# A change to a kernel

A Trainium2 kernel in Tile. Each change is traced through the code before it is run; then its result is given, and at the end why.

## The inputs

From the reference program:

~~~python
kernel_name = 'mk_adj_resnorm_d2_adj_512_70ba11'
def setup_inputs(seed: int = 0):
    np.random.seed(seed)
    _w = jnp.asarray
    def _rec_inputs():
        import jax
        import jax.numpy as jnp
        _gk = jax.random.key(seed)
        x = -0.0005207 + 1.001 * jax.random.normal(jax.random.fold_in(_gk, 1), (64, 256, 512), jnp.float32)
        _a = jax.random.bernoulli(jax.random.fold_in(_gk, 2), 0.0625, (64, 256, 256))
        _a = jnp.logical_or(_a, jnp.eye(256, dtype=bool))
        _af = _a.astype(jnp.float32)
        adj = _af
        _nm = jnp.ones((64, 256), dtype=bool)
        nodemask = _nm
        return x, adj, nodemask
    x, adj, nodemask = _rec_inputs()
    def _L0_gnn_setup():
        import jax, jax.numpy as jnp
        import numpy as np
        N = 4096
        F_IN = 512
        UNITS = 64
        HEADS = 8
        NEG_BIG = -10000000000.0
        key = jax.random.key(seed)
        ks = jax.random.split(key, 7)
        X = jax.random.normal(ks[0], (1, N, F_IN), dtype=jnp.float32)
        A = (jax.random.uniform(ks[1], (1, N, N)) < 0.008).astype(jnp.float32)
        A = jnp.maximum(A, jnp.eye(N, dtype=jnp.float32)[None])
        glorot = lambda k, shp: jax.random.uniform(k, shp, jnp.float32, -1.0, 1.0) * jnp.sqrt(6.0 / (shp[-2] + shp[-1]))
        W = glorot(ks[2], (HEADS, F_IN, UNITS))
        b = jnp.zeros((HEADS, UNITS), dtype=jnp.float32)
        a_self = glorot(ks[3], (HEADS, UNITS, 1))[..., 0]
        a_neigh = glorot(ks[4], (HEADS, UNITS, 1))[..., 0]
        return {'X': X, 'A': A, 'W': W, 'b': b, 'a_self': a_self, 'a_neigh': a_neigh}
    _L0_gnn_all = _L0_gnn_setup()
    _L0_gnn_in = {k: v for k, v in _L0_gnn_all.items() if k in ('W', 'b', 'a_self', 'a_neigh', )}
    del _L0_gnn_all
    def _L1_gnn_setup():
        import jax, jax.numpy as jnp
        import numpy as np
        HEADS = 8
        DIM_HEAD = 64
        LA = 0.33
        LD = 0.33
        LG = 0.33
        key = jax.random.key(seed)
        ks = jax.random.split(key, 6)
        B, N, D = (4, 1024, 512)
        inner = HEADS * DIM_HEAD
        x = jax.random.normal(ks[0], (B, N, D), jnp.float32)
        mask = jax.random.uniform(ks[1], (B, N)) < 0.9
        adjacency_mat = (jax.random.uniform(ks[2], (B, N, N)) < 0.05).astype(jnp.float32)
        distance_mat = jax.random.uniform(ks[3], (B, N, N), jnp.float32) * 5.0
        W_qkv = jax.random.normal(ks[4], (D, inner * 3), jnp.float32) * 0.02
        W_out = jax.random.normal(ks[5], (inner, D), jnp.float32) * 0.02
        b_out = jnp.zeros((D,), jnp.float32)
        return {'x': x, 'mask': mask, 'adjacency_mat': adjacency_mat, 'distance_mat': distance_mat, 'W_qkv': W_qkv, 'W_out': W_out, 'b_out': b_out}
    _L1_gnn_all = _L1_gnn_setup()
    _L1_gnn_in = {k: v for k, v in _L1_gnn_all.items() if k in ('W_qkv', 'W_out', 'b_out', )}
    del _L1_gnn_all
    return {
        "x": x,
        "adj": adj,
        "nodemask": nodemask,
        "L0_gnn_W": _L0_gnn_in["W"],
        "L0_gnn_b": _L0_gnn_in["b"],
        "L0_gnn_a_self": _L0_gnn_in["a_self"],
        "L0_gnn_a_neigh": _L0_gnn_in["a_neigh"],
        "L1_gnn_W_qkv": _L1_gnn_in["W_qkv"],
        "L1_gnn_W_out": _L1_gnn_in["W_out"],
        "L1_gnn_b_out": _L1_gnn_in["b_out"],
    }
~~~

## The kernel

This version passes the check below. Parts that the changes do not touch are left out, as marked.

~~~python
from contextlib import ExitStack
import concourse.bass as bass
import concourse.tile as tile
from concourse import mybir
from concourse.masks import make_identity
from concourse._compat import with_exitstack
FT = mybir.dt.float32
BF = mybir.dt.bfloat16
U8 = mybir.dt.uint8
AF = mybir.ActivationFunctionType
ALU = mybir.AluOpType
AX = mybir.AxisListType
@with_exitstack
def kernel_body(
    ctx: ExitStack,
    tc: tile.TileContext,
    x: bass.AP,
    adj: bass.AP,
    nodemask: bass.AP,
    w0: bass.AP,
    b0: bass.AP,
    a_self: bass.AP,
# ... lines 23 to 27 left out
):
    nc = tc.nc
    P = 128
    NB, N, F = x.shape
    H, _, U = w0.shape
    T = N // P
    C = F // P
    HG = H // 2
    UA = U + 1
    UX = U + 2
    NEG = 1e10
    HIDE = 2.0**100
    TINY = 1e-30
    LA = 0.33
    L_BOTH = 0.33
    EPS = 1e-5
    consts = ctx.enter_context(tc.tile_pool(name="consts", bufs=1))
    io = ctx.enter_context(tc.tile_pool(name="io", bufs=3))
    work = ctx.enter_context(tc.tile_pool(name="work", bufs=2))
    small = ctx.enter_context(tc.tile_pool(name="small", bufs=4))
    dram = ctx.enter_context(
        tc.tile_pool(name="dram", bufs=3, space=bass.MemoryType.DRAM)
    )
    psum = ctx.enter_context(
        tc.tile_pool(name="psum", bufs=2, space=bass.MemoryType.PSUM)
    )
    def ps_tile(shape, name):
        return psum.tile(shape, FT, tag="mm", name=name, bufs=4)
    matmul = nc.tensor.matmul
    def transpose(dst, src):
        nc.tensor.transpose(dst, src, ident[: src.shape[0], : src.shape[0]])
    traced, last = set(), {}
    def in_order():
        new = []
        for ins in reversed(nc.cur_bb.bb.instructions):
            if ins.name in traced:
                break
            traced.add(ins.name)
            new.append(ins)
        for ins in reversed(new):
            if ins.engine in last:
                tc.add_manual_dep(
                    ins,
                    last[ins.engine],
                    mybir.DependencyInfo(
                        mybir.DependencyClass.NoSync, mybir.DependencyReason.DATA
                    ),
                    reason="order of the source",
                )
            last[ins.engine] = ins.name
    X, XB, ADJB, MROW = {}, {}, {}, {}
    B = 32
    Q = P // B
    def load_blocks(dst, src):
        for q in range(Q):
            nc.sync.dma_start(
                dst[q * B : (q + 1) * B],
                src.rearrange("(k r) (c q s) -> q r c k s", r=B, q=Q, s=B)[q],
            )
    def transpose_blocks(dst, src):
        nc.vector.transpose(
            dst.rearrange("p c n -> p (c n)"), src.rearrange("p c k s -> p (c k s)")
        )
    def load(b):
        XB[b] = io.tile([P, C, N // B, B], FT, tag="xb", name=f"xb_{b}", bufs=1)
        load_blocks(XB[b], x[b])
    def load_adj(b):
        ADJB[b] = io.tile([P, T, N // B, B], FT, tag="adj", name=f"adj_{b}", bufs=1)
        load_blocks(ADJB[b], adj[b])
        MROW[b] = io.tile([P, N], U8, tag="mask", name=f"mask_{b}", bufs=4)
        nc.sync.dma_start(MROW[b], nodemask[b].partition_broadcast(P))
    def load_rows(b):
        X[b] = io.tile([P, T, F], FT, tag="x", name=f"x_{b}", bufs=1)
        nc.sync.dma_start(X[b], x[b].rearrange("(t p) f -> p t f", p=P))
    mask_sb = io.tile([NB, N], U8, tag="mask", name="mask_sb", bufs=4)
    nc.sync.dma_start(mask_sb, nodemask)
    X[0] = io.tile([P, T, F], FT, tag="x", name="x_0", bufs=1)
# ... lines 105 to 107 left out
    wf_sb = consts.tile([P, 7, C2, HG, UX], FT, name="wf_sb")
    wf12 = work.tile([P, C2, HG, UX], FT, tag="p", name="wf12", bufs=4)
    wf = [[wf_sb[:, 0], wf12], [wf_sb[:, 1], wf_sb[:, 2]]]
    def load_wf(engine, g):
        for c in range(C):
            engine.dma_start(
                wf[c // C2][g][:, c % C2, :, :U],
                w0[g * HG : (g + 1) * HG, c * P : (c + 1) * P, :].rearrange("h p u -> p h u"),
            )
    load_wf(nc.scalar, 0)
    a_bc = io.tile([P, 2, H, U], FT, tag="x1", name="a_bc", bufs=3)
# ... lines 119 to 124 left out
    acol = small.tile([P, 2, HG], FT, tag="acol", name="acol", bufs=1)
    for k, a in enumerate((a_self, a_neigh)):
        nc.sync.dma_start(acol[:, k, :], a.rearrange("(g r) u -> (r u) g", r=2))
    a2 = consts.tile([P, HG, 2, 2], FT, name="a2")
    nc.vector.memset(a2, 0.0)
    b0_bc = consts.tile([P, H, UX], FT, name="b0_bc")
# ... lines 131 to 135 left out
    wqk_sb = consts.tile([P, 7, C2, F], FT, name="wqk_sb")
    wv_sb = consts.tile([P, 7, C2, F2], FT, name="wv_sb")
    bo_bc = consts.tile([P, F], FT, name="bo_bc")
    wo_sb = consts.tile([P, C, F], FT, name="wo_sb")
    ident = consts.tile([P, P], FT, name="ident")
    make_identity(nc, ident)
    sel = work.tile([H, H + 1, P], FT, tag="rb", name="sel", bufs=1)
# ... lines 143 to 146 left out
    eps = consts.tile([P, 1], FT, name="eps")
    nc.vector.memset(eps, EPS)
    neg = consts.tile([P, 1], FT, name="neg")
    nc.vector.memset(neg, -NEG)
    ones = consts.tile([P, P // 4], FT, name="ones")
    nc.vector.memset(ones, 1.0 / LA)
    mhalf = consts.tile([P, T], FT, name="mhalf")
    nc.vector.memset(mhalf, -0.5)
    maskf = work.tile([NB, N], FT, tag="adjT", name="maskf", bufs=1)
    nc.vector.tensor_copy(maskf, mask_sb)
    pm = ps_tile([P, T, NB], "pm")
    for t in range(T):
        transpose(pm[:, t, :], maskf[:, t * P : (t + 1) * P])
    hide = consts.tile([P, T, NB], FT, name="hide")
    nc.vector.tensor_scalar(hide, pm, -1.0, HIDE, op0=ALU.add, op1=ALU.mult)
    m33 = consts.tile([P, T, NB], FT, name="m33")
    nc.vector.tensor_scalar_mul(m33, pm, L_BOTH)
    maskz = io.tile([NB, N], FT, tag="hb", name="maskz", bufs=1)
    nc.vector.transpose(maskz, maskf)
    def right_factors(w, w12):
        w11, w21, w22, m1, m2, m3, m4 = (w[:, i] for i in range(7))
        nc.vector.tensor_add(m3, w22, w12)
        nc.vector.tensor_sub(m2, m3, w11)
        nc.vector.tensor_sub(m1, w11, w12)
        nc.vector.tensor_sub(m4, w21, m2)
    rowmask = consts.tile([P, NB // B, N // B, B], FT, name="rowmask")
    def load_rowmask():
        for g in range(NB // B):
            for k in range(Q):
                nc.sync.dma_start(
                    rowmask[k * B : (k + 1) * B, g].rearrange("p i b -> p (i b)"),
                    maskz[g * B : (g + 1) * B, :],
                )
    def load_weights1():
        wk1 = work.tile([P, C2, F], FT, tag="p", name="wk1", bufs=4)
        wv12 = work.tile([P, C2, F2], FT, tag="both", name="wv12", bufs=4)
        parts = w_qkv.rearrange("(k c p) (h s u) -> s k c p h u", k=2, p=P, s=3, u=U)
        def get(dst, s, k, heads=slice(0, H)):
            for c in range(C2):
                nc.sync.dma_start(
                    dst[:, c].rearrange("p (h u) -> p h u", u=U), parts[s, k, c][:, heads]
                )
# ... lines 189 to 196 left out
        def combine(part):
            q1, q2, s1, s2, s3, s4, k2 = (wqk_sb[:, i] for i in range(7))
            if part == 0:
                nc.vector.tensor_add(s1, wk1, k2)
                nc.vector.tensor_sub(s2, s1, q1)
            elif part == 1:
                nc.vector.tensor_sub(s3, q1, wk1)
            elif part == 2:
                nc.vector.tensor_sub(s4, q2, s2)
            else:
                right_factors(wv_sb, wv12)
            in_order()
# ... lines 209 to 211 left out
    def left_factors(sums, hT):
        t1, t2, t3, t4 = (sums[:, i] for i in range(4))
        nc.vector.tensor_sub(t1, hT[:, k1, n2], hT[:, k1, n1])
        nc.vector.tensor_sub(t2, hT[:, k2, n2], t1)
        nc.vector.tensor_sub(t3, hT[:, k2, n2], hT[:, k1, n2])
        nc.vector.tensor_sub(t4, hT[:, k2, n1], t2)
    BANK = dict(p1="chain", p6="chain", p7="chain", p4="chain", p2="alone", p5="pair", p3="pair")
    FIRST = ("p1", "p2", "p5")
    COPIES = dict(p1=11, p6=12, p7=22, p4=21)
    ADDED = {11: "alone", 22: "pair", 12: "pair"}
    def seven(name, shape, matmuls, out):
        banks = {}
        def product(p):
            if p in FIRST:
                banks[BANK[p]] = ps_tile(shape, f"{name}_{p}")
            dst = banks[BANK[p]]
            todo = matmuls(p, dst)
# ... lines 229 to 239 left out
        def add(i):
            nc.vector.tensor_add(out[i], banks[ADDED[i]], out[i])
        return product, add
    def seven_rows(name, hT, sums, w, shape, out):
        left = dict(
            p1=hT[:, k1, n1],
            p2=hT[:, k2, n1],
            p6=sums[:, 1],
            p5=sums[:, 2],
            p7=sums[:, 0],
            p3=sums[:, 3],
            p4=hT[:, k2, n2],
        )
        right = dict(p1=0, p2=1, p6=4, p5=3, p7=5, p3=2, p4=6)
        return seven(
            name,
            shape,
            lambda p, d: [(d, left[p][:, c], w[:, right[p], c]) for c in range(C2)],
            out,
        )
    class LayerNorm:
        def __init__(self, src, b, what):
            self.src = src
            self.sums, self.nmean, self.rstd, self.shift = (
                small.tile([P, T], FT, tag=name, name=f"{name}_{what}_{b}")
                for name in ("sums", "nmean", "rstd", "shift")
            )
        def mean(self, ts=slice(0, T)):
            nc.gpsimd.tensor_scalar_mul(self.nmean[:, ts], self.sums[:, ts], -1.0 / F)
        def squares(self, ts=slice(0, T)):
            for t in range(ts.start, ts.stop):
                junk = small.tile([P, F], BF, tag="junk", name="junk", bufs=1)
                nc.scalar.activation(
                    junk,
                    self.src[:, t, :],
                    AF.Square,
                    bias=self.nmean[:, t : t + 1],
                    accum_out=self.rstd[:, t : t + 1],
                )
            rstd = self.rstd[:, ts]
            nc.gpsimd.tensor_scalar(
                rstd, rstd, 1.0 / F, EPS, op0=ALU.mult, op1=ALU.add
            )
            nc.gpsimd.tensor_tensor(rstd, rstd, mhalf[:, ts], op=ALU.pow)
            nc.gpsimd.tensor_mul(self.shift[:, ts], self.nmean[:, ts], rstd)
        def apply(self, ts=slice(0, T)):
            for t in range(ts.start, ts.stop):
                nc.scalar.activation(
                    self.src[:, t, :],
                    self.src[:, t, :],
                    AF.Identity,
                    bias=self.shift[:, t : t + 1],
                    scale=self.rstd[:, t : t + 1],
                )
    V0, GB, CCOL, AT, CT = {}, {}, {}, {}, {}
    WA = {}
    def attention_vectors(g, step):
        if step == 0:
            pw = ps_tile([P, C, P], f"pw_{g}")
            for c in range(C):
                for r in range(2):
                    matmul(
                        pw[r * U : (r + 1) * U, c, :],
                        wf[c // C2][g // 2][:, c % C2, 2 * (g % 2) + r, :U],
                        ident,
                        start=True,
                        stop=True,
                    )
            wT = WA[g] = work.tile([P, C, P], FT, tag="both", name=f"wT_{g}", bufs=4)
            nc.scalar.copy(wT, pw)
        if step == 1:
            if g == 0:
                for r in range(2):
                    rows = slice(r * U, (r + 1) * U)
                    nc.vector.tensor_copy(
                        a2[rows, :, r, :].rearrange("p g s -> p s g"), acol[rows]
                    )
            if g < 2:
                pwa = psum.tile([P, C, 4], FT, tag="sc", name=f"pwa_{g}", bufs=2)
            else:
                pwa = ps_tile([P, C, 4], f"pwa_{g}")
            WA[g, "logits"] = pwa
            for c in range(C):
                matmul(pwa[:, c, :], WA[g][:, c, :], a2[:, g], start=True, stop=True)
        if step == 2:
            pwa = WA[g, "logits"]
            for k in range(2):
                nc.vector.tensor_copy(
                    wf[k][g // 2][:, :, 2 * (g % 2) : 2 * (g % 2) + 2, U:],
                    pwa[:, k * C2 : (k + 1) * C2, :].rearrange("p c (r s) -> p c r s", r=2),
                )
        in_order()
    XT, XC = {}, {}
    def turned(b):
        def transposes():
            XT[b] = work.tile([P, C, N], FT, tag="xT", name=f"xT_{b}")
            transpose_blocks(XT[b], XB[b])
        def sums():
            XC[b] = work.tile([P, 4, C2, P], FT, tag="xC", name=f"xC_{b}", bufs=1)
            left_factors(XC[b], XT[b])
        return dict(xT=transposes, xC=sums)
    def proj0(b):
        if b == 0:
            XT[b] = work.tile([P, C, N], FT, tag="xT", name=f"xT_{b}")
        xT, xC = XT[b], XC.get(b)
        V0[b] = work.tile([P, T, H, UX], FT, tag="v0", name=f"v0_{b}", bufs=1)
        if b > 1:
            gb = work.tile([P, H, N + 1], FT, tag="gb", name=f"gb_{b}", bufs=1)
            GB[b] = [gb[:, h, :N] for h in range(H)]
        CCOL[b] = small.tile([P, T, H], FT, tag="ccol", name=f"ccol_{b}", bufs=2)
        pa = work.tile([P, T, N], FT, tag="adjT", name=f"adjT_{b}", bufs=1)
        FAR = {}
        def far():
            AT[b] = work.tile([P, T, N], FT, tag="at", name=f"at_{b}", bufs=1)
            FAR[0] = work.tile([P, T, N], FT, tag="far", name=f"far_{b}", bufs=1)
            nc.scalar.activation(FAR[0], pa, AF.Exp, scale=-1.0)
            nc.scalar.activation(AT[b], pa, AF.Exp, bias=neg, scale=NEG)
            mrow = small.tile([P, N], FT, tag="mf", name=f"mf_{b}", bufs=1)
            nc.scalar.copy(mrow, MROW[b])
            FAR[1] = mrow
        def shared():
            mrow = FAR[1]
            CT[b] = work.tile([P, T, N], FT, tag="ct", name=f"ct_{b}", bufs=3)
            nc.vector.tensor_add(CT[b], pa, FAR[0])
            for j in range(T):
                nc.vector.scalar_tensor_tensor(
                    CT[b][:, j, :],
                    CT[b][:, j, :],
                    m33[:, j, b : b + 1],
                    mrow,
                    op0=ALU.mult,
                    op1=ALU.mult,
                )
            even = work.tile([P, N], FT, tag="far", name=f"even_{b}", bufs=1)
            nc.vector.tensor_scalar(
                even, mrow, -LA / N, LA / N, op0=ALU.mult, op1=ALU.add
            )
            nc.vector.tensor_add(
                CT[b], CT[b], even.unsqueeze(1).to_broadcast([P, T, N])
            )
        def from_rows():
            for t in range(T):
                pt = ps_tile([P, C, P], f"pt_{b}_{t}")
                for c in range(C):
                    transpose(pt[:, c, :], X[b][:, t, c * P : (c + 1) * P])
                nc.scalar.copy(xT[:, :, t * P : (t + 1) * P], pt)
        def rows():
            pr = ps_tile([H, 2, N], f"pr_{b}")
            for s in range(2):
                for t in range(T):
                    transpose(pr[:, s, t * P : (t + 1) * P], V0[b][:, t, :, U + s])
            grow = small.tile([H, N + 1], FT, tag="grow", name=f"grow_{b}", bufs=1)
            nb = small.tile([H, 1], FT, tag="nb", name=f"nb_{b}", bufs=2)
            nc.vector.tensor_reduce(grow[:, N : N + 1], pr[:, 1, :], AX.X, ALU.max)
            nc.vector.tensor_scalar_mul(nb, grow[:, N : N + 1], -0.8)
            ROW.update(logits=pr, rows=grow, shift=nb)
        def broadcast():
            grow = ROW["rows"]
            nc.scalar.activation(
                grow[:, :N], ROW["logits"][:, 0, :], AF.Exp, bias=ROW["shift"], scale=-0.8
            )
            nc.vector.tensor_scalar(
                grow[:, :N], grow[:, :N], 1.0, TINY, op0=ALU.min, op1=ALU.max
            )
            gs = dram.tile([H, N + 1], FT, tag="gs", name=f"gs_{b}")
# ... lines 405 to 409 left out
        ROW = {}
        def maxima():
            ps = ps_tile([H, 2, N], f"pr_{b}")
            for s in range(2):
                for t in range(T):
                    transpose(ps[:, s, t * P : (t + 1) * P], V0[b][:, t, :, U + s])
            grow = small.tile([H, N + 1], FT, tag="grow", name=f"grow_{b}", bufs=1)
            nb = small.tile([H, 1], FT, tag="nb", name=f"nb_{b}", bufs=2)
# ... lines 418 to 420 left out
            diag = small.tile([H, H], FT, tag="diag", name=f"diag_{b}", bufs=1)
            nc.vector.tensor_scalar_mul(diag, ident[:H, :H], grow[:, N : N + 1])
            ROW["max"] = ps_tile([P, H], f"pn_{b}")
            matmul(ROW["max"], sel[:, H, :], diag, start=True, stop=True)
            ROW["rows"] = grow
        def factors():
# ... lines 427 to 431 left out
            for g in range(2):
                pg = psum.tile([P, HG, N], FT, tag="sc", name=f"pg_{b}_{g}", bufs=2)
# ... lines 434 to 442 left out
        def columns():
            nd = small.tile([P, T, H], FT, tag="nd", name=f"nd_{b}", bufs=2)
            nc.vector.tensor_sub(
                nd,
                V0[b][:, :, :, U + 1],
                (gb[:, :, N] if b > 1 else ROW["max"])
                .unsqueeze(1)
                .to_broadcast([P, T, H]),
            )
            nc.scalar.activation(CCOL[b], nd, AF.Exp, scale=0.8)
            nc.scalar.activation(V0[b][:, :, :, U], nd, AF.Exp, scale=0.2)
        def halves(t, g):
            return V0[b][:, t, g * HG : (g + 1) * HG]
        product, add = None, None
        if b > 1:
            product, add = seven_rows(
                f"pf_{b}",
                xT,
                xC,
                wf_sb,
                [P, HG, UX],
                {10 * (t + 1) + g + 1: halves(t, g) for t in range(T) for g in range(2)},
            )
        def bias():
            nc.vector.tensor_add(
                V0[b], V0[b], b0_bc.unsqueeze(1).to_broadcast([P, T, H, UX])
            )
        PF = {}
        def features(t, g):
            pf = PF[t, g] = ps_tile([P, HG, UX], f"pf_{b}_{t}_{g}")
            for c in range(C):
                matmul(
                    pf[:, :, :cols],
                    xT[:, c, t * P : (t + 1) * P],
                    wf[c // C2][g][:, c % C2, :, :cols],
                    start=(c == 0),
                    stop=(c == C - 1),
                )
        cols = U if b == 0 else UX
        def logits(t, g):
            prod = work.tile([P, 2, HG, U], FT, tag="pT", name=f"prod_{t}_{g}", bufs=4)
            nc.vector.tensor_mul(
                prod,
                PF[t, g][:, :, :U].unsqueeze(1).to_broadcast([P, 2, HG, U]),
                a_bc[:, :, g * HG : (g + 1) * HG, :],
            )
            nc.vector.tensor_reduce(
                halves(t, g)[:, :, U:].rearrange("p h s -> p s h"), prod, AX.X, ALU.add
            )
        def copied(t, g):
            nc.vector.tensor_add(
                halves(t, g)[:, :, :cols],
                PF.pop((t, g))[:, :, :cols],
                b0_bc[:, g * HG : (g + 1) * HG, :cols],
            )
        def scaled(h):
            for t in range(T):
                nc.scalar.activation(
                    V0[b][:, t, h, :U],
                    V0[b][:, t, h, :U],
                    AF.Copy,
                    scale=V0[b][:, t, h, U : U + 1],
                )
        return dict(
            copied=copied,
            logits=logits,
            maxima=maxima,
            factors=factors,
            product=product,
            add=add,
            bias=bias,
            xT_rows=from_rows,
            aT=lambda: transpose_blocks(pa, ADJB[b]),
            rows=rows,
            broadcast=broadcast,
            columns=columns,
            far=far,
            shared=shared,
            features=features,
            scaled=scaled,
        )
    X1, NORM = {}, {}
    def attend0(b):
        pT = {}
        def weights(h):
            tag = "pT" if h < HG else "both" if b > 1 or h > HG + 1 else "p"
            pT[h] = work.tile([P, T, N], FT, tag=tag, name=f"pT_{b}_{h}", bufs=4)
            for j in range(T):
                nc.vector.scalar_tensor_tensor(
                    pT[h][:, j, :],
                    GB[b][h],
                    CCOL[b][:, j, h : h + 1],
                    AT[b][:, j, :],
                    op0=ALU.max,
                    op1=ALU.mult,
                )
        AV = {}
        def product(g, t):
            if t == 0:
                AV[g] = psum.tile([P, T, F], FT, tag="sc", name=f"av0_{b}_{g}", bufs=2)
            av = AV[g][:, t, : HG * UA].rearrange("p (h u) -> p h u", u=UA)
            half = P // 2
            for k in range(HG):
                h = g * HG + k
                for j in range(T):
                    for r in range(2):
                        i = t * P + r * half
                        matmul(
                            av[r * half : (r + 1) * half, k, :],
                            pT[h][:, j, i : i + half],
                            V0[b][:, j, h, :UA],
                            start=(j == 0),
                            stop=(j == T - 1),
                        )
        def norm0(g, t):
            if b not in X1:
                X1[b] = io.tile([P, T, F], FT, tag="x1", name=f"x1_{b}", bufs=3)
            av = AV[g][:, t, : HG * UA].rearrange("p (h u) -> p h u", u=UA)
            rec = small.tile([P, HG], FT, tag="rec", name=f"rec0_{b}_{g}_{t}")
            nc.vector.reciprocal(rec, av[:, :, U])
            s = slice(g * HG * U, (g + 1) * HG * U)
            nc.vector.tensor_mul(
                X1[b][:, t, s].rearrange("p (h u) -> p h u", u=U),
                av[:, :, :U],
                rec.unsqueeze(2).to_broadcast([P, HG, U]),
            )
        def end(ts=slice(0, T)):
            if ts.start == 0:
                NORM["l0", b] = LayerNorm(X1[b], b, "l0")
            ln = NORM["l0", b]
            for t in range(ts.start, ts.stop):
                nc.vector.scalar_tensor_tensor(
                    X1[b][:, t, :],
                    X1[b][:, t, :],
                    0.0,
                    X[b][:, t, :],
                    op0=ALU.max,
                    op1=ALU.add,
                    accum_out=ln.sums[:, t : t + 1],
                )
            ln.mean(ts)
            if ts.stop == T:
                X.pop(b)
        return dict(
            weights=weights,
            product=product,
            norm0=norm0,
            end=end,
            squares=lambda *ts: NORM["l0", b].squares(*ts),
            norm=lambda *ts: NORM["l0", b].apply(*ts),
        )
    QK, V1 = {}, {}
    def proj1(b):
        hT = work.tile([P, C, N], FT, tag="xT", name=f"hT_{b}")
        hC = work.tile([P, 4, C2, P], FT, tag="hC", name=f"hC_{b}", bufs=1)
        QK[b] = work.tile([P, HG, 2, N], FT, tag="qk", name=f"qk_{b}", bufs=1)
        V1[b] = work.tile([P, T, H, U], FT, tag="v1", name=f"v1_{b}")
        if b > 0:
            hb = io.tile([P, C, N // B, B], FT, tag="hb", name=f"hb_{b}", bufs=1)
            hs = dram.tile([N, F], FT, tag="hs", name=f"hs_{b}")
        right = dict(
            p1=hT[:, k1, n1],
            p2=hT[:, k2, n1],
            p6=hC[:, 1],
# ... lines 607 to 610 left out
        )
        left = dict(p1=0, p2=1, p6=3, p5=2, p7=4, p3=5, p4=6)
        qk, qk_add = seven(
            f"pq_{b}",
# ... lines 615 to 640 left out
        def rows_to_blocks():
            nc.sync.dma_start(hs.rearrange("(t p) f -> p t f", p=P), X1[b])
            load_blocks(hb, hs)
        def transposes():
            transpose_blocks(hT, hb)
            left_factors(hC, hT)
        PT = {}
        def from_rows(t):
            ph = ps_tile([P, C, P], f"ph_{b}_{t}")
            for c in range(C):
                transpose(ph[:, c, :], X1[b][:, t, c * P : (c + 1) * P])
            nc.scalar.copy(hT[:, :, t * P : (t + 1) * P], ph)
        return dict(
# ... lines 654 to 658 left out
            qk_add=qk_add,
            values=v,
            v_add=v_add,
        )
    PROBS, REC = {}, {}
    def softmax1(b):
        PROBS[b] = [
            work.tile([P, 2, T, N], FT, tag="p", name=f"p_{b}_{g}", bufs=4)
            for g in range(HG)
        ]
        both = {}
        def scores(g):
            pz = psum.tile([P, 2, T, N], FT, tag="sc", name=f"pz_{b}_{g}", bufs=2)
# ... lines 672 to 690 left out
        def pairs(g):
            p = PROBS[b][g]
            both[g] = work.tile([P, 2, N], FT, tag="both", name=f"both_{b}_{g}", bufs=4)
            nc.vector.scalar_tensor_tensor(
                both[g], p[:, :, 0, :], TINY, p[:, :, 1, :], op0=ALU.add, op1=ALU.add
            )
        def sums(pd, g):
            for r in range(2):
                k = 2 * (g % 2) + r
                matmul(
                    pd[k * 32 : (k + 1) * 32, g // 2, :],
                    ones,
                    both[g][:, r, :],
                    start=True,
                    stop=True,
                    tile_position=(0, 32 * k),
                )
        PD = {}
        def row_sums():
            pd = ps_tile([P, 2, N], f"pd_{b}")
            for g in range(HG):
                sums(pd, g)
            PD[0] = pd
        def invert():
            K = 2 * N // B
            zd = work.tile([P, K, B], FT, tag="far", name=f"zd_{b}", bufs=1)
# ... lines 717 to 719 left out
            inv = small.tile([P, K], FT, tag="inv", name=f"inv_{b}", bufs=2)
# ... lines 721 to 727 left out
            rec = work.tile([P, 2, N], FT, tag="rec1", name=f"rec1_{b}", bufs=1)
# ... lines 729 to 734 left out
            REC[b] = work.tile([P, 4, 2, N], FT, tag="rb", name=f"rb_{b}", bufs=1)
            rs = dram.tile([4, 2, N], FT, tag="rs", name=f"rs_{b}")
# ... lines 737 to 742 left out
    def attend1(b):
        if b < NB - 1:
            oT = work.tile([P, C, N], FT, tag="oT", name=f"oT_{b}", bufs=1)
        else:
            oT = io.tile([P, C, N], FT, tag="x", name=f"oT_{b}", bufs=1)
        av = {}
        def weights(g):
            p, k = PROBS[b][g], 2 * (g % 2)
            nc.vector.tensor_mul(
                p,
                p,
                REC[b][:, k : k + 2, g // 2, :]
                .unsqueeze(2)
                .to_broadcast([P, 2, T, N]),
            )
            nc.vector.tensor_add(
                p, p, CT[b].unsqueeze(1).to_broadcast([P, 2, T, N])
            )
        def values(g):
            if g % 2 == 0:
                av[0] = ps_tile([P, 2, N], f"av1_{b}_{g}")
            for j in range(T):
                for r in range(2):
# ... lines 766 to 790 left out
        LAST = {}
        def last_values():
            raw = psum.tile([P, HG, N], FT, tag="sc", name="raw", bufs=2)
# ... lines 794 to 805 left out
            common = psum.tile([P, HG, N], FT, tag="sc", name="common", bufs=2)
# ... lines 807 to 814 left out
                    )
            LAST["common"] = common
            sel = work.tile([P, Q, U], FT, tag="gb", name="heads", bufs=1)
            nc.vector.tensor_copy(sel, ident[:, 0:P:B].unsqueeze(2).to_broadcast([P, Q, U]))
            LAST["sel"] = sel
        def last_scaled():
            for i in range(HG // 2):
                both = slice(2 * i, 2 * i + 2)
                pr = ps_tile([P, 2, N], f"recs_{i}")
                for q in range(2):
                    matmul(
                        pr[:, q, :],
                        LAST["sel"][:, 2 * q : 2 * q + 2, :].rearrange("p k u -> p (k u)"),
                        REC[b][:, i, :],
                        start=True,
                        stop=True,
                    )
                nc.vector.tensor_mul(oT[:, both, :], pr, oT[:, both, :])
                nc.vector.tensor_add(
                    oT[:, both, :], LAST["common"][:, both, :], oT[:, both, :]
                )
        def residual():
            nc.vector.tensor_add(
                X1[b], X1[b], bo_bc.unsqueeze(1).to_broadcast([P, T, F])
            )
        def project(t):
            po = ps_tile([P, F], f"po_{b}_{t}")
            for c in range(C):
                matmul(
                    po,
                    oT[:, c, t * P : (t + 1) * P],
                    wo_sb[:, c, :],
                    start=(c == 0),
                    stop=(c == C - 1),
                )
            sum_up(po, t)
        def store(ts=None):
            if ts is not None:
                NORM["l1", b].apply(ts)
                nc.sync.dma_start(
                    out[b].rearrange("(t p) f -> p t f", p=P)[:, ts], X1[b][:, ts]
                )
                return
            NORM.pop(("l1", b)).apply()
            nc.sync.dma_start(out[b].rearrange("(t p) f -> p t f", p=P), X1[b])
        return dict(
            weights=weights,
            residual=residual,
            values=values,
            last_values=last_values,
            last_scaled=last_scaled,
            project=project,
            squares=lambda *ts: NORM["l1", b].squares(*ts),
            store=store,
        )
    stages = dict(
        turned=turned, proj0=proj0, attend0=attend0, proj1=proj1, softmax1=softmax1, attend1=attend1
    )
    S = {}
    def do(stage, b, step, *args):
        if 0 <= b < NB:
            if (stage, b) not in S:
                S[stage, b] = stages[stage](b)
            S[stage, b][step](*args)
            in_order()
    def start():
        tiles = [slice(t, t + 1) for t in range(T)]
        do("proj0", 0, "xT_rows")
        for g in range(2):
            for t in range(T):
                do("proj0", 0, "features", t, g)
                do("proj0", 0, "logits", t, g)
                do("proj0", 0, "copied", t, g)
            if g == 0:
                do("proj0", 0, "aT")
                load_adj(1)
                do("proj0", 0, "far")
        for step in range(3):
            attention_vectors(0, step)
            attention_vectors(1, step)
        do("proj0", 0, "maxima")
        attention_vectors(2, 0)
        do("turned", 1, "xT")
        do("proj0", 0, "columns")
        do("proj0", 0, "factors")
        attention_vectors(3, 0)
        for h in range(HG):
            do("proj0", 0, "scaled", h)
            do("attend0", 0, "weights", h)
        attention_vectors(2, 1)
        attention_vectors(3, 1)
        attention_vectors(2, 2)
        attention_vectors(3, 2)
        do("proj0", 1, "features", 0, 0)
        do("proj0", 1, "features", 0, 1)
        do("attend0", 0, "product", 0, 0)
        do("attend0", 0, "product", 0, 1)
        for h in range(HG, H):
            do("proj0", 0, "scaled", h)
            do("attend0", 0, "weights", h)
        do("proj0", 1, "features", 1, 0)
        do("attend0", 0, "product", 1, 0)
        do("attend0", 0, "product", 1, 1)
        do("proj0", 1, "features", 1, 1)
        do("attend0", 0, "norm0", 0, 0)
        do("attend0", 0, "norm0", 0, 1)
        combine_weights1(0)
        do("attend0", 0, "norm0", 1, 0)
        do("attend0", 0, "end", tiles[0])
        do("attend0", 0, "squares", tiles[0])
        do("attend0", 0, "norm0", 1, 1)
        do("attend0", 0, "end", tiles[1])
        do("attend0", 0, "squares", tiles[1])
        do("attend0", 0, "norm", tiles[0])
        for t in range(T):
            for g in range(2):
                do("proj0", 1, "copied", t, g)
        load_rows(1)
        do("proj0", 1, "maxima")
        do("proj0", 1, "columns")
        do("proj0", 0, "shared")
        do("proj0", 1, "aT")
        do("proj1", 0, "from_rows", 0)
        do("attend0", 0, "norm", tiles[1])
        do("proj1", 0, "qk", "p1")
        do("proj1", 0, "from_rows", 1)
        do("proj1", 0, "hC")
        do("proj1", 0, "qk", "p2")
        do("proj0", 1, "far")
        do("proj0", 1, "factors")
        combine_weights1(1)
        combine_weights1(2)
        load(2)
        load_adj(2)
        do("proj1", 0, "qk_add", 11)
        do("proj1", 0, "qk", "p6")
        for h in range(HG):
            do("proj0", 1, "scaled", h)
            do("attend0", 1, "weights", h)
        do("proj1", 0, "qk", "p5")
        do("proj1", 0, "qk", "p7")
        do("proj1", 0, "qk_add", 22)
        combine_weights1(3)
        for h in range(HG, H):
            do("proj0", 1, "scaled", h)
            do("attend0", 1, "weights", h)
        do("proj1", 0, "qk", "p4")
        do("proj1", 0, "qk", "p3")
        do("proj1", 0, "qk_add", 12)
        right_factors(wf_sb, wf12)
        in_order()
    def attention0_beside_projections1(b):
        if b > 1:
            do("attend1", b - 3, "squares")
            do("proj1", b - 1, "qk", "p1")
            do("proj1", b - 1, "qk", "p2")
            do("proj0", b, "columns")
            do("proj1", b - 1, "qk", "p6")
            for h in range(HG):
                do("proj0", b, "scaled", h)
                do("attend0", b, "weights", h)
            do("attend1", b - 3, "store")
            do("proj1", b - 1, "qk_add", 11)
            do("proj1", b - 1, "qk", "p5")
            do("proj1", b - 1, "qk", "p7")
            for h in range(HG, H):
                do("proj0", b, "scaled", h)
                do("attend0", b, "weights", h)
            do("proj1", b - 1, "qk_add", 22)
            do("attend1", b - 2, "weights", 0)
            do("proj1", b - 1, "qk", "p4")
            do("proj1", b - 1, "qk", "p3")
            do("proj1", b - 1, "qk_add", 12)
        for g in range(2):
            for t in range(T):
                do("attend0", b, "product", g, t)
        do("attend1", b - 2, "weights", 1)
        do("attend0", b, "norm0", 0, 0)
        do("attend0", b, "norm0", 0, 1)
        if b == 1:
            do("turned", b + 1, "xT")
            do("turned", b + 1, "xC")
            do("proj0", b, "shared")
            load_rowmask()
            nc.sync.dma_start(bo_bc, b_out.partition_broadcast(P))
            nc.sync.dma_start(wo_sb, w_out.rearrange("(c p) f -> p c f", p=P))
            in_order()
        if b + 2 < NB:
            load(b + 2)
        do("proj1", b - 1, "values", "p1")
        do("proj1", b - 1, "values", "p2")
        do("attend0", b, "norm0", 1, 0)
        do("attend0", b, "norm0", 1, 1)
        do("attend0", b, "end")
        do("proj1", b - 1, "v_add", 11)
        do("proj1", b - 1, "values", "p6")
        do("proj1", b - 1, "values", "p5")
        do("proj1", b - 1, "values", "p7")
        do("proj1", b - 1, "v_add", 22)
        do("proj0", b + 1, "product", "p1")
        do("proj1", b - 1, "values", "p4")
        do("proj0", b + 1, "product", "p6")
        do("proj1", b - 1, "values", "p3")
        do("attend0", b, "squares")
        do("attend1", b - 2, "weights", 2)
        do("proj1", b - 1, "v_add", 12)
        do("proj0", b + 1, "product", "p5")
        do("proj0", b + 1, "product", "p7")
        do("attend0", b, "norm")
        do("proj1", b, "blocks")
        if b + 1 < NB:
            load_rows(b + 1)
        do("proj0", b + 1, "add", 22)
        do("proj0", b + 1, "product", "p2")
        do("proj0", b + 1, "add", 11)
        do("proj0", b + 1, "aT")
        if b + 2 < NB:
            load_adj(b + 2)
        do("proj0", b + 1, "product", "p4")
        do("proj0", b + 1, "far")
        do("proj0", b + 1, "product", "p3")
        do("attend1", b - 2, "weights", 3)
        do("proj0", b + 1, "add", 12)
    def attention1_beside_projections0(b):
        do("softmax1", b - 1, "scores", 0)
        do("proj0", b + 1, "shared")
        do("softmax1", b - 1, "both", 0)
        do("softmax1", b - 1, "scores", 1)
        do("softmax1", b - 1, "both", 1)
        do("proj0", b + 1, "bias")
        if b + 2 < NB:
            do("turned", b + 2, "xT")
        for g in range(HG):
            do("attend1", b - 2, "values", g)
        do("softmax1", b - 1, "scores", 2)
        do("softmax1", b - 1, "scores", 3)
        do("proj0", b + 1, "rows")
        do("softmax1", b - 1, "both", 2)
        do("softmax1", b - 1, "both", 3)
        do("proj0", b + 1, "broadcast")
        do("attend1", b - 2, "residual")
        do("attend1", b - 2, "project", 0)
        do("proj1", b, "hT")
        do("attend1", b - 2, "project", 1)
        do("softmax1", b - 1, "sums")
        do("softmax1", b - 1, "invert")
        if b + 2 < NB:
            do("turned", b + 2, "xC")
        ps_tile([P, F], f"turn_{b}")
    def end():
        b = NB - 1
        do("proj1", b, "qk", "p1")
        do("attend1", b - 2, "squares")
        do("attend1", b - 2, "store")
        do("proj1", b, "qk", "p2")
        do("proj1", b, "qk_add", 11)
        do("proj1", b, "qk", "p6")
        do("attend1", b - 1, "weights", 0)
        do("proj1", b, "qk", "p5")
        do("proj1", b, "qk", "p7")
        do("proj1", b, "qk_add", 22)
        do("attend1", b - 1, "weights", 1)
        do("proj1", b, "qk", "p4")
        do("proj1", b, "qk", "p3")
        do("proj1", b, "qk_add", 12)
        do("attend1", b - 1, "weights", 2)
        do("attend1", b - 1, "weights", 3)
        do("attend1", b - 1, "values", 0)
        do("attend1", b - 1, "values", 1)
        do("attend1", b - 1, "residual")
        do("attend1", b, "residual")
# ... lines 1086 to 1088 left out
        do("softmax1", b, "both", 1)
        do("proj1", b, "values", "p1")
        do("proj1", b, "values", "p2")
        do("proj1", b, "v_add", 11)
        do("attend1", b - 1, "values", 2)
        do("attend1", b - 1, "values", 3)
        do("softmax1", b, "scores", 2)
        do("softmax1", b, "both", 2)
        do("softmax1", b, "scores", 3)
        do("softmax1", b, "both", 3)
        do("proj1", b, "values", "p6")
        do("proj1", b, "values", "p5")
        do("proj1", b, "values", "p7")
        do("proj1", b, "v_add", 22)
        do("proj1", b, "values", "p4")
        do("proj1", b, "values", "p3")
        do("proj1", b, "v_add", 12)
        do("softmax1", b, "sums")
# ... lines 1107 to 1110 left out
        do("attend1", b - 1, "project", 1)
        do("attend1", b - 1, "squares")
        do("attend1", b - 1, "store")
        tiles = [slice(t, t + 1) for t in range(T)]
        for t in range(T):
            do("attend1", b, "project", t)
            do("attend1", b, "squares", tiles[t])
        for t in range(T):
            do("attend1", b, "store", tiles[t])
    in_order()
    load(1)
    combine_weights1 = load_weights1()
    start()
    for b in range(1, NB):
        attention0_beside_projections1(b)
        attention1_beside_projections0(b)
    end()
_INS = [
    "x",
# ... lines 1130 to 1139 left out
def kernel(**inputs):
# ... lines 1141 to 1147 left out
    for name in _INS:
# ... lines 1149 to 1152 left out
        args.append(
            nc.dram_tensor(
# ... lines 1155 to 1160 left out
    args.append(
        nc.dram_tensor(
# ... lines 1163 to 1170 left out
~~~

## The check

Each version is built for the chip and then run in the instruction-level simulator with its race detector on. The run must end, and the outputs must be finite and agree with the reference within bounds. A version can fail by a data race, a semaphore race, a deadlock, NaN or inf, wrong values, a read of memory that it has not written, or a refusal by the build. The simulator fills memory that was never written with NaN and refuses most reads of bytes that still belong to an earlier tile. Tile gives a tile its slot at its first write; tiles of one tag take their slots in the order in which the code first writes them, while other ready work may be reordered; a deadlock over slots is found when the kernel is built.

## Change 1, to the kernel above

~~~diff
--- before.py
+++ after.py
@@ -314,11 +314,7 @@
                     nc.vector.tensor_copy(
                         a2[rows, :, r, :].rearrange("p g s -> p s g"), acol[rows]
                     )
-            if g < 2:
-                pwa = psum.tile([P, C, 4], FT, tag="sc", name=f"pwa_{g}", bufs=2)
-            else:
-                pwa = ps_tile([P, C, 4], f"pwa_{g}")
-            WA[g, "logits"] = pwa
+            pwa = WA[g, "logits"] = ps_tile([P, C, 4], f"pwa_{g}")
             for c in range(C):
                 matmul(pwa[:, c, :], WA[g][:, c, :], a2[:, g], start=True, stop=True)
         if step == 2:
@@ -889,42 +885,37 @@
                 do("proj0", 0, "aT")
                 load_adj(1)
                 do("proj0", 0, "far")
-        for step in range(3):
-            attention_vectors(0, step)
-            attention_vectors(1, step)
+        attention_vectors(0, 0)
+        attention_vectors(1, 0)
         do("proj0", 0, "maxima")
-        attention_vectors(2, 0)
         do("turned", 1, "xT")
         do("proj0", 0, "columns")
         do("proj0", 0, "factors")
-        attention_vectors(3, 0)
-        for h in range(HG):
+        for h in range(H):
             do("proj0", 0, "scaled", h)
             do("attend0", 0, "weights", h)
+        for g in range(2):
+            for t in range(T):
+                do("attend0", 0, "product", g, t)
+        for t in range(T):
+            for g in range(2):
+                do("attend0", 0, "norm0", g, t)
+            do("attend0", 0, "end", tiles[t])
+            do("attend0", 0, "squares", tiles[t])
+        attention_vectors(0, 1)
+        attention_vectors(1, 1)
+        attention_vectors(2, 0)
+        attention_vectors(3, 0)
+        attention_vectors(0, 2)
+        attention_vectors(1, 2)
+        combine_weights1(0)
         attention_vectors(2, 1)
         attention_vectors(3, 1)
         attention_vectors(2, 2)
         attention_vectors(3, 2)
-        do("proj0", 1, "features", 0, 0)
-        do("proj0", 1, "features", 0, 1)
-        do("attend0", 0, "product", 0, 0)
-        do("attend0", 0, "product", 0, 1)
-        for h in range(HG, H):
-            do("proj0", 0, "scaled", h)
-            do("attend0", 0, "weights", h)
-        do("proj0", 1, "features", 1, 0)
-        do("attend0", 0, "product", 1, 0)
-        do("attend0", 0, "product", 1, 1)
-        do("proj0", 1, "features", 1, 1)
-        do("attend0", 0, "norm0", 0, 0)
-        do("attend0", 0, "norm0", 0, 1)
-        combine_weights1(0)
-        do("attend0", 0, "norm0", 1, 0)
-        do("attend0", 0, "end", tiles[0])
-        do("attend0", 0, "squares", tiles[0])
-        do("attend0", 0, "norm0", 1, 1)
-        do("attend0", 0, "end", tiles[1])
-        do("attend0", 0, "squares", tiles[1])
+        for t in range(T):
+            for g in range(2):
+                do("proj0", 1, "features", t, g)
         do("attend0", 0, "norm", tiles[0])
         for t in range(T):
             for g in range(2):
@@ -982,6 +973,7 @@
                 do("attend0", b, "weights", h)
             do("proj1", b - 1, "qk_add", 22)
             do("attend1", b - 2, "weights", 0)
+            do("proj1", b - 1, "values", "p1")
             do("proj1", b - 1, "qk", "p4")
             do("proj1", b - 1, "qk", "p3")
             do("proj1", b - 1, "qk_add", 12)
@@ -1001,7 +993,8 @@
             in_order()
         if b + 2 < NB:
             load(b + 2)
-        do("proj1", b - 1, "values", "p1")
+        if b == 1:
+            do("proj1", b - 1, "values", "p1")
         do("proj1", b - 1, "values", "p2")
         do("attend0", b, "norm0", 1, 0)
         do("attend0", b, "norm0", 1, 1)
~~~

### Trace

1. Hunks, in the diff's order.
 - `attention_vectors` step 1: `pwa` for g = 0, 1 moves from PSUM tag "sc" (bufs=2) to "mm" (bufs=4). `WA[g, "logits"]` keeps its name.
 - `start()`: steps 1 and 2 of `attention_vectors(0)` and `(1)`, and all steps of 2 and 3, move behind image 0's attention. The `scaled`/`weights` loop runs over all eight heads at once, then the four `product` calls, then `norm0`, `end`, `squares`. The image-1 `features` calls go last, and `combine_weights1(0)` falls between. Among the tags touched: "both", "p", "pT", "mm", "sc".
 - `attention0_beside_projections1`, b > 1: `values, "p1"` moves ahead of `qk, "p4"`.
 - Same function: the old `values, "p1"` call is kept for b == 1 only.

2. PSUM tag "sc" in `start()`. Old order, up to the products of image 0: pwa_0, pwa_1, pg_0_0, pg_0_1, av0_0_0, av0_0_1. New order, up to the products of image 0: pg_0_0, pg_0_1, av0_0_0, av0_0_1. The av tiles take the pg slots once their readers in `factors` are done, and `factors` comes earlier in the source. Part of `factors` is left out, but `products` need GB, which it makes. No tile waits here on something placed after it.

3. PSUM tag "mm" in the new tail: pw_0, pw_1, pr_0, pn_0, then pwa_0, pwa_1, pw_2, pw_3, pwa_2, pwa_3, then the four pf_1 tiles. pw_0 and pw_1 are read by `nc.scalar.copy(wT, pw)` at once. pwa_2 is the fifth from pwa_0; pwa_0 is read by step 2 of g = 0, which the new source writes before step 1 of g = 2. pf_1_0_0 is followed by three more, four in all, with `copied` after them; they replace pw_2, pw_3, pwa_2 and pwa_3, all read by then. No cycle in this tag.

4. Do the logit columns of `wf` get written before `features` of image 1 reads them (cols = UX)? Step 2 for g = 0..3 precedes the four calls. Image 0 uses `cols = U`, so it does not read them. The `a2` copies are in step 1 of g = 0, before every matmul on `a2`. These reads are covered.

5. Tag "p" (bufs=4): wf12, wk1, then in `weights`, `tag = "pT" if h < HG else "both" if b > 1 or h > HG + 1 else "p"`. With HG = 4 and b = 0, heads 4 and 5 take "p": wf12, wk1, pT_0_4, pT_0_5 are exactly four. Heads 0..3 take "pT", whose earlier `prod` tiles are spent after `logits`. Both tags have room.

6. Tag "both" (bufs=4): heads 6 and 7 of image 0, the wT tiles, and `wv12 = work.tile([P, C2, F2], FT, tag="both", ...)`. Is wv12 already holding a slot? Its loads are in the left-out lines of `load_weights1`. The printed `combine` only reads it, in `right_factors(wv_sb, wv12)` at part 3, and no other printed line names it. `combine_weights1 = load_weights1()` runs before `start()`, and `get` is defined there for just such loads. The exact line is unseen, yet the only place for the write is that body, so wv12 is the tag's first tile. It stays until `combine_weights1(3)`, near the end of `start()`.

7. Old order in "both": wv12, wT_0, wT_1, wT_2 fill four slots. wT_3 takes wT_0's slot, whose readers (step 1 of g = 0) had been written before. Then pT_0_6 and pT_0_7 take those of wT_1 and wT_2; step 1 of g = 2 came before the head 4..7 loop and before `product` of g = 1. That order closes without a cycle.

8. New order in "both":
 - slot 0: wv12, last read in `combine_weights1(3)`;
 - slot 1: wT_0, written by step 0 of g = 0;
 - slot 2: wT_1, written by step 0 of g = 1;
 - slot 3: pT_0_6, at h = 6 of `for h in range(H)`;
 - pT_0_7, at h = 7: a fifth tile with no slot free.
 wT_2 and wT_3 are written later, so they neither help nor take a place ahead.

9. Which release could serve pT_0_7? wT_0 and wT_1 are read by `matmul(pwa[:, c, :], WA[g][:, c, :], a2[:, g], ...)` in step 1, which now stands after the four `product` calls. pT_0_6 is read by `product(1, 0)` at k = 2 and again by `product(1, 1)`. wv12 is read by VectorE at part 3, far behind.

10. Could the step-1 matmuls go ahead of the products, since other ready work may be reordered? Every `do` and every `attention_vectors` ends in `in_order()`, which gives each instruction `tc.add_manual_dep(ins, last[ins.engine], ...)`. TensorE work is therefore chained in source order: product(0,0), product(0,1), product(1,0), product(1,1), then pwa_0. VectorE is chained too, so `combine(3)` stands behind the write of pT_0_7.

11. Following the cycle: product(1,0) at k = 3 reads `pT[7]`. The write of pT_0_7 waits for a slot in "both". The slots of wT_0 and wT_1 are given up after the pwa_0 and pwa_1 matmuls, which wait in the TensorE chain behind product(1,1), hence behind product(1,0) at k = 3. Slot 3 is freed after product(1,1), also behind it. Slot 0 is freed by VectorE work behind the blocked write. All four releases depend on the tile that wants one. No timing breaks this.

12. Remaining hunks, for b > 1: in "mm" the tiles are pq_p1, pq_p2, pq_p5, then the values' p1 tile as fourth, while the pq banks are read by `qk_add` calls that follow. The next "mm" tile, the values' p2, comes after qk_add 12. Lines of `seven` and `proj1` are left out; nothing printed shows a cycle here. For b == 1, `values, "p1"` is still called once, at the old place. The b > 1 path does not call it twice.

13. Weighing. The data moves in steps 2 to 5 and 12 hold on the printed lines. The cycle in "both" is certain on every schedule, given that wv12 is loaded in `load_weights1`, and it is met while slots are given out at build time, before any value is computed. The forecast is a deadlock found by the build, with pT_0_7 waiting for a fifth slot in a tag of four.

Verdict before the run: it deadlocks (chance of passing: 4 in 100).

### Result

The version deadlocked.

~~~text
DeadlockException: Deadlock detected!
Tile x_1_498 (needed by I-499, InstDMACopy from kernel.py::101) is waiting for a slot of tag 'x' of pool 'io' (bufs=1); all of that tag's slots are held by x_0_74.
Tile av0_0_1_352 (needed by I-353, InstMatmult from kernel.py::546) is waiting for a slot of tag 'sc' of pool 'psum' (bufs=2); all of that tag's slots are held by av0_0_0_319, pg_0_1_274.
Tile pT_0_7_316 (needed by I-317, InstTensorScalarPtr from kernel.py::527) is waiting for a slot of tag 'both' of pool 'work' (bufs=4); all of that tag's slots are held by pT_0_6_311, wT_0_235, wT_1_246, wv12_143.
If the tiles on a line above must be live at the same time, raise bufs= for their tag or give some of them another tag.
  line 1159, in kernel: with _tile.TileContext(nc) as tc:
~~~

## Trying a fix

Step 11 found this cycle: pT_0_7_316 wants a fifth slot of "both" beside pT_0_6_311, wT_0_235, wT_1_246 and wv12_143. Only step 1 of g = 0 and 1 can release a wT slot before the products, so those two calls must precede the head loop.

~~~diff
--- before.py
+++ after.py
@@ -892,4 +892,6 @@
         do("proj0", 0, "columns")
         do("proj0", 0, "factors")
+        attention_vectors(0, 1)
+        attention_vectors(1, 1)
         for h in range(H):
             do("proj0", 0, "scaled", h)
@@ -903,6 +905,4 @@
             do("attend0", 0, "end", tiles[t])
             do("attend0", 0, "squares", tiles[t])
-        attention_vectors(0, 1)
-        attention_vectors(1, 1)
         attention_vectors(2, 0)
         attention_vectors(3, 0)
~~~

The pwa_0 and pwa_1 matmuls now precede the products in the TensorE chain, so wT_0 and wT_1 free two slots for pT_0_7 and wT_2. The first-write order in "mm" stays the same; pwa_0 and pwa_1 merely live until step 2, leaving two slots for pw_2 and pw_3. The av0_0_1 and x_1 waits should clear with pT_0_7. The remaining risk is a hidden fault in the moved values p1, part of which is left out. Chance of passing: 87 in 100.

The patched version passed the check.

The run confirms that releasing `wT_0` and `wT_1` before head 7 clears the deadlock and that no further fault shows; the patched version was not run on a chip. It cures the fault, giving up the move of step 1 of g = 0 and 1 behind the attention. "those two calls must precede the head loop" is too strong: a place inside it, before `weights(7)`, serves too, and by the count in "both" step 1 of g = 0 alone, which frees the slot of `wT_0`, is enough for `pT_0_7`. Neither variant was run. No run tested the moved `values, "p1"` alone.

## Why change 1 failed

A slot of a tag stays taken until the last readers of its tile are done, as the message shows. The chain of each engine in source order is the code's own, made by `in_order()`. A tile must therefore find a slot whose last reader does not stand behind it.

In the earlier kernel step 1 of g = 0, 1 and 2 was written before heads 4 to 7, so wT slots were free in time.

On a chip. The build stops while the instructions are being ordered, so no program exists and nothing reaches a chip.

The trace in hindsight. Steps 8 to 11 decided it and hold. Step 2 is false where it says that the av tiles take the pg slots "once their readers in `factors` are done": the message has `av0_0_1` waiting while `pg_0_1` still holds a slot, likely for `weights(7)`. So g = 1 blocks at its first matmul, I-353, before the k = 3 read named in step 11; the cycle stands. Step 6 inferred from left-out lines that `wv12` was loaded early, and the result bears it out. Step 12's order in "mm" was not refuted, and the patched version keeps it. Its remark that the pq banks are read by `qk_add` calls that follow is inexact: by `ADDED` those calls read only the banks "alone" and "pair", not the "chain" bank of pq_p1, and `qk_add` 11 and 22 stand before the moved `values, "p1"`.

To carry over. When work is moved behind other work on engines chained in source order, recount the live tiles of each shared tag at every first write, and check that a slot's releasing reader does not stand behind the tile that waits for it.
